# A change to a kernel

A Trainium2 kernel in raw Bass. Each change is traced through the code before it is run; then its result is given, and at the end why.

## The inputs

From the reference program:

~~~python
kernel_name = 'mk_prb_d2_jaxref_r8_6b1a92'
~~~

The reference program's inputs, by name, type and shape:

~~~text
L0_attn_hidden_states: float32 [2, 1024, 256]
L0_attn_W_qkvz: float32 [256, 12288]
L0_attn_W_ba: float32 [256, 64]
L0_attn_conv_w: float32 [8192, 4]
L0_attn_dt_bias: float32 [32]
L0_attn_A_log: float32 [32]
L0_attn_norm_w: float32 [128]
L0_attn_W_out: float32 [4096, 256]
L0_ffn_W_r: float32 [8, 256]
L0_ffn_b_r: float32 [8]
L0_ffn_W1: float32 [1024, 256]
L0_ffn_b1: float32 [1024]
L0_ffn_W2: float32 [256, 1024]
L0_ffn_b2: float32 [256]
L0_ffn_A1: float32 [8, 8, 256]
L0_ffn_B1: float32 [8, 1024, 8]
L0_ffn_A2: float32 [8, 8, 1024]
L0_ffn_B2: float32 [8, 256, 8]
L1_attn_Wq: float32 [16, 256]
L1_attn_Wk: float32 [16, 256]
L1_attn_Wog: float32 [256, 256]
L1_attn_Wig: float32 [256, 256]
L1_attn_Wo: float32 [256, 256]
L1_attn_g_norm_w: float32 [256]
L1_ffn_w_gate: float32 [256, 1024]
L1_ffn_w_up: float32 [256, 1024]
L1_ffn_w_down: float32 [1024, 256]
~~~

## The kernel

This version passes the check below. Parts that the changes do not touch are left out, as marked.

~~~python
from contextlib import ExitStack, contextmanager
import concourse.bass as bass
from concourse import mybir
F32 = mybir.dt.float32
U32 = mybir.dt.uint32
ALU = mybir.AluOpType
ACT = mybir.ActivationFunctionType
AX = mybir.AxisListType
P = 128
B, T, D = 2, 1024, 256
KT = D // P
C = T // P
NT = B * C
HK, HV, DK = 16, 32, 128
U = 4
# ... lines 16 to 22 left out
class Step:
# ... lines 24 to 29 left out
    def at(self, scale=1, add=0):
        return self.count(scale * self.off + add, scale * SLOTS)
    def done(self, back=0):
        return self.at(1, 1 - back)
    def pairs(self, scale=1, add=0):
        return self.count(scale * (self.off // 2) + add, scale * SLOTS // 2)
    def head(self, scale=1, add=0):
        return self.count(scale * (self.off // C) + add, scale * SLOTS // C)
# ... lines 38 to 40 left out
    def back(self, lag):
        return Step(self.i, self.k - lag)
# ... lines 43 to 45 left out
def phase_semaphores(nc):
    held = []
    def new(name):
        held.append(nc.alloc_semaphore(name))
        return held[-1]
    yield new
    nc.clear_and_free_semaphores(held)
    nc.all_engine_barrier()
def masks(nc, ctx):
# ... lines 55 to 61 left out
    made = ctx.enter_context(nc.semaphore("masks_made"))
# ... lines 63 to 78 left out
def delta_rule(nc, ins, m, acc, xn, xnT, gates):
    S_P, S_S, S_F, S_L, S_D, S_E = 0, 1, 2, 5, 6, 7
    RING = 4
    with ExitStack() as ctx:
# ... lines 83 to 102 left out
        N = [sb(f"N{r}", [P, U, P]) for r in range(RING)]
        attn = [sb(f"attn{r}", [P, U, P]) for r in range(RING)]
        kd = [sb(f"kd{r}", [P, U, P]) for r in range(RING)]
        vb = [sb(f"vb{r}", [P, U, P]) for r in range(RING)]
        Tp = [sb(f"Tp{r}", [P, 2, U, 64]) for r in range(2)]
        Wp = [sb(f"Wp{r}", [P, 2, U, 64]) for r in range(2)]
        Wf = sb("Wf", [P, U, P])
# ... lines 110 to 117 left out
        Xs64 = sb("Xs64", [P, U, 64])
        S = sb("S", [P, U, P])
# ... lines 120 to 128 left out
        bank = [ctx.enter_context(nc.psum_tensor(f"bank{i}", [P, 512], F32)) for i in range(8)]
        bU = [b[:].rearrange("p (u n) -> p u n", u=U) for b in bank]
        bB = [b[:].rearrange("p (b n) -> p b n", b=B) for b in bank]
        bH = [b[:, 0:256].rearrange("p (u n) -> p u n", u=U) for b in bank]
        bG = [b[:, 256:512].rearrange("p (u n) -> p u n", u=U) for b in bank]
# ... lines 134 to 148 left out
        (x16_mm, w1_mm, w2_mm, w3_mm, x64_mm, w64_mm) = (ev(n) for n in (
            "x16_mm", "w1_mm", "w2_mm", "w3_mm", "x64_mm", "w64_mm"))
        (xs_rdy, w1_rdy, w2_rdy, w3_rdy, t64_rdy, xs64_rdy, w64_rdy) = (ev(n) for n in (
            "xs_rdy", "w1_rdy", "w2_rdy", "w3_rdy", "t64_rdy", "xs64_rdy", "w64_rdy"))
# ... lines 153 to 177 left out
        def ends(eng, s, sem, t, back=0):
            if s.i is None:
                wait(eng, sem, min(t.done(back), STEPS))
        def held(eng, val):
            if not isinstance(val, int):
                eng.to_reg(val)
            return val
        def wait(eng, sem, val):
            if not (isinstance(val, int) and val <= 0):
                eng.wait_ge(sem, val)
# ... lines 188 to 193 left out
        with nc.Block() as block:
            @block.sync
            def _(sp):
# ... lines 197 to 205 left out
                def weights(s):
# ... lines 207 to 209 left out
                    if t.c == 0:
                        free = held(sp, t.at(1, -1))
# ... lines 212 to 218 left out
                    if t.c == 1:
                        free = held(sp, t.at(1, -1))
# ... lines 221 to 225 left out
                    if t.c == 5:
                        free = held(sp, t.at(1, -5))
# ... lines 228 to 230 left out
                    if t.c == 7:
                        free = held(sp, t.at(1, -7))
# ... lines 233 to 235 left out
                def base_out(s):
# ... lines 237 to 239 left out
                    rows, made, before, sent, solved = (held(sp, v) for v in (
                        t.pairs(ROWS, ROWS), t.pairs(1, 1), t.pairs(32), t.pairs(16, 16), t.at(1, -2)))
# ... lines 242 to 244 left out
                    wait(sp, t_in, before)
# ... lines 246 to 249 left out
                    wait(sp, w_in, before)
# ... lines 251 to 262 left out
                def dump(s):
# ... lines 264 to 266 left out
                    made, read, sent, free = (held(sp, v) for v in (t.done(), t.pairs(16), t.at(16, 16), t.pairs()))
# ... lines 268 to 270 left out
                    sp.dma_start(units(nd, U * (t.c % 2), U), N[t.c % RING][:]).then_inc(n_out, 16)
# ... lines 272 to 284 left out
            def _(pool):
                pool.memset(conv[0][:], 0.0).then_inc(setup, 1)
                pool.memset(S[:], 0.0)
                pool.memset(Wf[:], 0.0)
# ... lines 289 to 313 left out
                def derive(s):
# ... lines 315 to 318 left out
                    made, free = held(pool, t.done()), held(pool, t.done(6))
# ... lines 320 to 367 left out
                def base_start(t):
                    read, sent = held(pool, t.pairs(16, 16)), held(pool, t.pairs(16))
# ... lines 370 to 376 left out
                    pool.wait_ge(base_in, t.pairs(2, 1))
                    pool.memset(Tb[:].rearrange("p i c -> p (i c)")[:, ::17], 1.0).then_inc(base_in, 1)
                    pool.wait_ge(base_in, t.pairs(2, 2))
                def base_row(t, j):
                    tmp = btmp[:, 0:(15 - j) * j].rearrange("p (i c) -> p i c", c=j)
                    if j > 1:
                        pool.wait_ge(row_rdy, t.pairs(ROWS, j - 1))
# ... lines 384 to 386 left out
                    pool.wait_ge(tmp_rdy, t.pairs(ROWS, j))
# ... lines 388 to 395 left out
                def base_rest(s):
# ... lines 397 to 400 left out
                        base_row(t, j)
                    pool.wait_ge(m["made"], 2)
                    pool.wait_ge(row_rdy, t.pairs(ROWS, ROWS))
                    pool.tensor_copy(Wb[:], Tb[:].rearrange("p i c -> p c i")).then_inc(base_rdy, 1)
                def norm_scale(s):
                    c = last_chunk(s, S_E + 1)
                    if c is None or c >= C:
                        return
                    two = slice(2 * c, 2 * c + 2)
                    pool.wait_ge(ln_mv, c + 1)
                    pool.tensor_scalar(lrs[:, two], lmv[:, two, 1], LN_EPS, None, ALU.add).then_inc(ln_ve, 1)
                    pool.wait_ge(ln_ve, c + 1)
                    pool.tensor_tensor(lrs[:, two], lrs[:, two], mhalf[:, 0:2], ALU.pow).then_inc(ln_rs, 1)
                def body(s):
                    derive(s)
                    causal(s)
                    halo(s)
                    base_rest(s)
                    step_gates(s)
                    out_scale(s)
                    base_first(s)
                    norm_scale(s)
                pipeline(pool, body)
            @block.tensor
            def _(pe):
                pe.wait_ge(setup, 4)
                def state_in(s):
                    t = s.back(S_D)
                    if not t.live:
                        return
                    wait(pe, S_rdy, t.done(1))
                    wait(pe, gT_rdy, t.done(2))
                    ends(pe, s, o_rdy, t, 1)
                    for j, done in enumerate((ks_mm, qs_mm)):
                        for b in range(B):
                            i = pe.matmul(bB[6 + j][:, b], chunk(kq_of(t), t, j, b),
                                          S[:, 2 * b:2 * b + 2, :].rearrange("p v n -> p (v n)"), start=True, stop=True)
                        i.then_inc(done, 1)
                def x16(s):
                    t = s.back(S_L)
# ... lines 441 to 450 stand in the diff
                    i.then_inc(x16_mm, 1)
                def w1(s):
                    t = s.back(S_L)
# ... lines 454 to 464 stand in the diff
                    i.then_inc(w1_mm, 1)
                def w2(s):
                    t = s.back(S_L)
                    if not t.live:
                        return
                    done = held(pe, t.done())
                    pe.wait_ge(m["made"], 2)
                    wait(pe, w1_rdy, done)
                    for u in range(U):
                        for h in (slice(0, 64), slice(64, P)):
                            i = pe.matmul(bH[5][h, u], Xs[h, u, :], Wk[0][h, u, :], start=True, stop=True)
                    i.then_inc(w2_mm, 1)
                def w3(s):
                    t = s.back(S_L)
                    if not t.live:
                        return
                    done = held(pe, t.done())
                    pe.wait_ge(m["made"], 2)
                    wait(pe, w2_rdy, done)
                    for u in range(U):
                        pe.matmul(bG[4][0:64, u], Wk[1][0:64, u, :], Xs[0:64, u, :], start=True, stop=True)
                    for u in range(U):
                        for h in (slice(0, 64), slice(64, P)):
# ... lines 488 to 502 stand in the diff
                    if not t.live:
# ... lines 504 to 513 stand in the diff
                    if not t.live:
                        return
                    y = kq_of(t)
                    wait(pe, y_rdy, t.pairs(2, 1))
                    wait(pe, kd_rdy, t.done(1))
                    for j in range(2):
                        for b in range(B):
                            i = pe.transpose(bU[2][:, 2 * j + b], chunk(y, t, j, b), m["ident"][:])
                    i.then_inc(kq_tp, 1)
                    wait(pe, N_rdy, t.done(1))
                    wait(pe, attn_rdy, t.done(1))
                    for b in range(B):
                        i = pe.matmul(bB[3][:, b], chunk(y, t, 0, b), y[:, :, b, (t.c % 2) * P:(t.c % 2 + 1) * P],
                                      start=True, stop=True)
                    i.then_inc(gram_mm, 1)
                    pe.wait_ge(gtri_rdy, t.done())
                    wait(pe, zz_rdy, t.done(4))
                    ends(pe, s, araw_rdy, t, -1)
                    pe.matmul(bank[1][:], m["gt"][:], gtri[:].rearrange("p u n -> p (u n)"), start=True,
                              stop=True).then_inc(dt_mm, 1)
                def values(s):
                    t = s.back(S_F)
                    if not t.live:
                        return
                    wait(pe, y_rdy, t.pairs(2, 2))
                    wait(pe, acc_rdy, t.done(6))
                    ends(pe, s, braw_rdy, t, -1)
                    for b in range(B):
                        for v in range(2):
                            i = pe.transpose(bU[0][:, 2 * b + v], chunk(yv, t, v, b), m["ident"][:])
                    i.then_inc(v_tp, 1)
                def project(s, j):
                    t = s.back(S_P)
                    if not t.live:
                        return
                    w = wv if t.c % 2 else wkq
                    if t.c % 2:
                        pe.wait_ge(wv_in, t.head(32, 32))
                    else:
                        pe.wait_ge(wkq_in, t.head(64, 64))
                    if j:
                        wait(pe, vb_rdy, t.done(2))
                        ends(pe, s, braw_rdy, t, 1)
                    else:
                        wait(pe, exp_rdy, t.done(2))
                        ends(pe, s, araw_rdy, t, 1)
                    q = t.c // 2
                    for k in range(KT):
                        i = pe.matmul(bank[1 - j][:], w[:, k, j * P:(j + 1) * P],
                                      xnT[:, k, q * 512:(q + 1) * 512].rearrange("p (c b n) -> p b c n", c=2, b=B),
                                      start=(k == 0), stop=(k == KT - 1))
                    i.then_inc(pb_mm if j else pa_mm, 1)
                def zproj(s):
                    t = s.back(S_L)
# ... lines 568 to 570 left out
                    wait(pe, araw_rdy, min(t.done(-S_L), STEPS) if t.i is None else t.done(-S_L))
                    ends(pe, s, exp_rdy, t, S_F - S_L)
# ... lines 573 to 579 left out
                def solve(s):
# ... lines 581 to 584 left out
                    pe.wait_ge(w64_rdy, t.done())
                    for u in range(U):
                        i = pe.matmul(bU[6][:, u], Wf[:, u, :], R[:, u, :], start=True, stop=True)
                    i.then_inc(u_mm, 1)
                def apply(s):
# ... lines 590 to 593 left out
                    pe.wait_ge(oq_rdy, t.done())
                    for u in range(U):
                        i = pe.matmul(bU[7][:, u], kd[t.c % RING][:, u, :], Us[:, u, :], start=True, stop=True)
                    i.then_inc(up_mm, 1)
                    for u in range(U):
                        i = pe.matmul(bU[6][:, u], attn[t.c % RING][:, u, :], Us[:, u, :], start=True, stop=True)
                    i.then_inc(au_mm, 1)
                def gated_tp(s):
                    t = s.back(S_E)
                    if not t.live:
                        return
                    pe.wait_ge(gatn_rdy, t.done())
                    wait(pe, o_rdy, min(t.done(-1), STEPS) if t.i is None else t.done(-1))
                    for u in range(U):
                        i = pe.transpose(bU[6][:, u], gatn[:, u, :], m["ident"][:])
                    i.then_inc(g_tp, 1)
                def project_out(s):
                    t = s.back(S_E)
                    if not t.live:
                        return
                    pe.wait_ge(gT_rdy, t.done())
                    wait(pe, wo_in, t.head(16, 16))
                    wait(pe, braw_rdy, min(t.done(-S_E), STEPS) if t.i is None else t.done(-S_E))
                    ends(pe, s, vb_rdy, t, S_F - S_E)
                    ends(pe, s, acc_rdy, t, 1)
                    for h in range(2):
                        for v in range(2):
                            i = pe.matmul(bB[0][:, h], gT[:, 2 * h + v, :], wout[:, v, :], start=(v == 0), stop=(v == 1))
                    i.then_inc(out_mm, 1)
                def norm_tp(s):
                    c = last_chunk(s, S_E + 3)
                    if c is None or c >= C:
                        return
                    pe.wait_ge(ln_xn, c + 1)
                    pe.wait_ge(kd_rdy, STEPS)
                    if c:
                        pe.wait_ge(ln_out, c)
                    for k in range(KT):
                        for h in range(2):
                            i = pe.transpose(bU[2][:, 2 * k + h], xn[:, 2 * c + h, k * P:(k + 1) * P], m["ident"][:])
# ... lines 634 to 651 stand in the diff
                    norm_tp(s)
                pipeline(pe, body)
            @block.scalar
            def _(act):
                act.wait_ge(setup, 4)
                act.wait_ge(nw_in, 16)
                def silu(s):
                    t = s.back(S_S)
                    if not t.live:
                        return
                    wait(act, tap_a[0], t.done())
                    wait(act, tap_b[0], t.done())
                    if t.c % 2:
                        wait(act, v_tp, t.at(1, -1))
                    else:
                        wait(act, qs_mm, t.at(1, -6))
                    y = yv if t.c % 2 else kq_of(t)
                    act.activation(y[:], conv[t.c % 2][:], ACT.Tanh, scale=0.5).then_inc(tanh_rdy, 1)
                def ztanh(s):
                    t = s.back(S_D)
                    if not t.live:
                        return
                    act.wait_ge(z_mm, t.done())
                    wait(act, gat_rdy, t.done(1))
                    act.activation(zz[:], bB[1], ACT.Tanh, scale=0.5).then_inc(zt_rdy, 1)
                def from_state(s):
                    t = s.back(S_D)
                    if not t.live:
                        return
                    act.wait_ge(qs_mm, t.done())
                    wait(act, o_rdy, t.done(1))
                    for u in range(U):
                        i = act.activation(oq[:, u, :], bU[7][:, u], ACT.Copy, scale=gs[t.c][:, GAM, u:u + 1])
                    i.then_inc(oq_rdy, 1)
                def norms(s):
                    t = s.back(S_F)
                    if not t.live:
                        return
                    act.wait_ge(kq_tp, t.done())
                    for q in range(4):
# ... lines 692 to 698 left out
                    wait(act, N_rdy, t.done(1))
                    wait(act, attn_rdy, t.done(1))
                    act.activation(ET[:], bU[1], ACT.Exp).then_inc(exp_rdy, 1)
                def kdec(s):
                    t = s.back(S_F)
                    if not t.live:
                        return
                    act.wait_ge(gs_rdy, t.done())
                    wait(act, up_mm, t.done(RING))
                    for u in range(U):
                        i = act.activation(kd[t.c % RING][:, u, :], bU[2][:, u // 2], ACT.Copy, scale=gs[t.c][:, DEC, u:u + 1])
                    i.then_inc(kd_rdy, 1)
                def vscale(s):
                    t = s.back(S_F)
                    if not t.live:
                        return
                    act.wait_ge(v_tp, t.done())
                    act.wait_ge(der_rdy, t.done())
                    wait(act, R_rdy, t.done(RING))
                    for u in range(U):
                        i = act.activation(vb[t.c % RING][:, u, :], bU[0][:, u], ACT.Copy,
                                           scale=ty[t.c][:, VS, u // 2:u // 2 + 1])
                    i.then_inc(vb_rdy, 1)
                def squares(s):
                    t = s.back(S_D)
                    if not t.live:
                        return
                    act.wait_ge(gat_rdy, t.done())
                    for u in range(U):
                        i = act.activation(junkg[:, u, :], gat[:, u, :], ACT.Square, accum_out=ty[t.c][:, SSG, u:u + 1])
                    i.then_inc(ssg_rdy, 1)
                def evac(s, j):
                    t = s.back(S_P)
                    if not t.live:
                        return
                    h = t.c % 2
                    act.wait_ge(pb_mm if j else pa_mm, t.done())
                    act.wait_ge(halo_rdy, t.done())
                    wait(act, y_rdy, t.done(2))
                    act.activation(raw[h][:, j, :, 3:], bB[1 - j], ACT.Copy)
# ... lines 739 to 749 stand in the diff
                        return
                    act.wait_ge(g_tp, t.done())
                    for b in range(B):
                        i = act.activation(gT[:].rearrange("p (h v) (b n) -> p b v h n", h=2, b=B)[:, b],
                                           bank[6][:, 256 * b:256 * b + 256].rearrange("p (v h n) -> p v h n", v=2, h=2),
                                           ACT.Copy, scale=nw[:, 0:1])
                    i.then_inc(gT_rdy, 1)
                def normed(s):
                    t = s.back(S_E)
                    if not t.live:
                        return
                    act.wait_ge(sc_rdy, t.done())
                    for u in range(U):
                        i = act.activation(gatn[:, u, :], gat[:, u, :], ACT.Copy, scale=ty[t.c][:, SC, u:u + 1])
                    i.then_inc(gatn_rdy, 1)
                def norm_ev(s):
                    c = last_chunk(s, S_E + 3)
                    if c is None or c >= C:
                        return
                    act.wait_ge(ln_tp, c + 1)
                    act.activation(xnT[:, :, 256 * c:256 * c + 256], bank[2][:].rearrange("p (k n) -> p k n", k=KT),
                                   ACT.Copy).then_inc(ln_out, 1)
                def body(s):
# ... lines 773 to 787 stand in the diff
            @block.vector
            def _(dve):
                dve.wait_ge(setup, 4)
                for h in (slice(0, 64), slice(64, P)):
                    i = dve.tensor_copy(mkP[h], mkX[h, h])
                i.then_inc(setup, 1)
                dve.wait_ge(setup, 5)
                def add_w64(s):
                    t = s.back(S_D)
# ... lines 797 to 803 stand in the diff
                        return
                    dve.wait_ge(out_mm, t.done())
                    a = acc[:, 2 * t.c:2 * t.c + 2, :].rearrange("p b d -> p (b d)")
                    dve.tensor_tensor(a, a, bank[0][:], ALU.add).then_inc(acc_rdy, 1)
                def norm_stats(s):
                    c = last_chunk(s, S_E + 1)
                    if c is None or c >= C:
                        return
                    dve.wait_ge(acc_rdy, STEPS - C + c + 1)
                    for n in (2 * c, 2 * c + 1):
                        i = dve.bn_stats(lst[:, n, :], acc[:, n, :])
                    i.then_inc(ln_st, 1)
                    dve.wait_ge(ln_st, c + 1)
                    for n in (2 * c, 2 * c + 1):
                        i = dve.bn_aggr(lmv[:, n, :], lst[:, n, :])
                    i.then_inc(ln_mv, 1)
                def norm_apply(s):
                    c = last_chunk(s, S_E + 2)
                    if c is None or c >= C:
                        return
                    dve.wait_ge(ln_rs, c + 1)
                    for n in (2 * c, 2 * c + 1):
                        i = dve.tensor_scalar(xn[:, n, :], acc[:, n, :], lmv[:, n:n + 1, 0], lrs[:, n:n + 1],
                                              ALU.subtract, ALU.mult)
                    i.then_inc(ln_xn, 1)
                def rhs(s):
                    t = s.back(S_D)
                    if not t.live:
                        return
                    dve.wait_ge(ks_mm, t.done())
                    dve.wait_ge(vb_rdy, t.done())
                    wait(dve, u_mm, t.done(1))
                    for u in range(U):
                        i = dve.scalar_tensor_tensor(out=R[:, u, :], in0=bU[6][:, u], scalar=gs[t.c][:, NGAM, u:u + 1],
                                                     in1=vb[t.c % RING][:, u, :], op0=ALU.mult, op1=ALU.add)
                    i.then_inc(R_rdy, 1)
                def gate(s):
                    t = s.back(S_D)
                    if not t.live:
                        return
# ... lines 844 to 846 left out
                def xev16(s):
                    t = s.back(S_L)
# ... lines 849 to 852 left out
                    dve.tensor_tensor(Xs[:], bH[5], mkP[:].unsqueeze(1).broadcast_to([P, U, 64]), ALU.mult
                                      ).then_inc(xs_rdy, 1)
                def add_w1(s):
                    t = s.back(S_L)
# ... lines 857 to 859 left out
                    dve.tensor_tensor(Wk[0][:], Wp[t.c // 2 % 2][:, t.c % 2], bH[4], ALU.add).then_inc(w1_rdy, 1)
                def add_w2(s):
                    t = s.back(S_L)
                    if not t.live:
                        return
                    dve.wait_ge(w2_mm, t.done())
                    dve.tensor_tensor(Wk[1][:], Wp[t.c // 2 % 2][:, t.c % 2], bH[5], ALU.add).then_inc(w2_rdy, 1)
                def add_w3(s):
                    t = s.back(S_L)
                    if not t.live:
                        return
                    W, T = Wp[t.c // 2 % 2], Tp[t.c // 2 % 2][0:64, t.c % 2]
                    dve.wait_ge(w3_mm, t.done())
                    dve.tensor_tensor(T, T, bG[4][0:64], ALU.add).then_inc(t64_rdy, 1)
                    wait(dve, u_mm, t.done(1))
                    for h in (slice(0, 64), slice(64, P)):
                        i = dve.tensor_tensor(Wf[h, :, h], W[h, t.c % 2], bH[4][h], ALU.add)
                    i.then_inc(w3_rdy, 1)
# ... lines 878 to 886 left out
                def uscale(s):
                    t = s.back(S_D)
                    if not t.live:
                        return
                    dve.wait_ge(u_mm, t.done())
                    wait(dve, au_mm, t.done(1))
                    dve.tensor_tensor(Us[:], bU[6], ty[t.c][:, CC, :].unsqueeze(2).broadcast_to([P, U, P]),
                                      ALU.mult).then_inc(Us_rdy, 1)
                def strict(s):
# ... lines 896 to 901 left out
                    wait(dve, x64_mm, t.done(RING))
                    wait(dve, n_out, t.at(16, 16 - 16 * RING))
                    for u in range(U):
                        i = dve.scalar_tensor_tensor(out=N[t.c % RING][:, u, :], in0=ET[:, u, :],
# ... lines 906 to 908 left out
                def attention(s):
# ... lines 910 to 913 left out
                    wait(dve, au_mm, t.done(RING))
                    for b in range(B):
                        i = dve.tensor_tensor(attn[t.c % RING][:, 2 * b:2 * b + 2, :], ET[:, 2 * b:2 * b + 2, :],
                                              bB[3][:, b, P:].unsqueeze(1).broadcast_to([P, 2, P]), ALU.mult)
                    i.then_inc(attn_rdy, 1)
                def update(s):
                    t = s.back(S_D)
                    if not t.live:
                        return
                    dve.wait_ge(up_mm, t.done())
                    for u in range(U):
                        i = dve.scalar_tensor_tensor(out=S[:, u, :], in0=S[:, u, :], scalar=gs[t.c][:, GLAST, u:u + 1],
                                                     in1=bU[7][:, u], op0=ALU.mult, op1=ALU.add)
                    i.then_inc(S_rdy, 1)
                def output(s):
                    t = s.back(S_D)
                    if not t.live:
                        return
                    dve.wait_ge(au_mm, t.done())
                    dve.wait_ge(oq_rdy, t.done())
                    wait(dve, gatn_rdy, t.done(1))
                    dve.tensor_tensor(gat[:], oq[:], bU[6], ALU.add).then_inc(o_rdy, 1)
                    dve.wait_ge(o_rdy, t.done())
                    dve.wait_ge(zz_rdy, t.done())
                    dve.tensor_tensor(gat[:].rearrange("p u n -> p (u n)"), gat[:].rearrange("p u n -> p (u n)"),
                                      zz[:].rearrange("p b n -> p (b n)"), ALU.mult).then_inc(gat_rdy, 1)
                def taps(s, j):
                    t = s.back(S_P)
                    if not t.live:
                        return
                    h = t.c % 2
                    cw = cv if h else ckq
                    done = tap_b if j else tap_a
                    dve.wait_ge(braw_rdy if j else araw_rdy, t.done())
                    for k in (2, 1, 0):
                        if k < 2:
                            dve.wait_ge(done[k + 1], t.done())
                        dve.scalar_tensor_tensor(out=conv[h][:, j], in0=raw[h][:, j, :, k:k + 256],
                                                 scalar=cw[:, j, k:k + 1], in1=conv[h][:, j], op0=ALU.mult,
                                                 op1=ALU.add).then_inc(done[k], 1)
# ... lines 954 to 972 stand in the diff
                pipeline(dve, body)
E8, RK, FFN = 8, 8, 1024
ER, FT = E8 * RK, FFN // P
GA = ER + E8
def routed_tiles(nc, ctx):
    sb = lambda n, sh, d=F32: ctx.enter_context(nc.sbuf_tensor(n, sh, d))
    return {
        "w1T": sb("w1T", [P, KT, FFN]), "w2A": sb("w2A", [P, FT, D + ER]), "b1c": sb("b1c", [P, FT]),
        "b2r": sb("b2r", [P, D]), "b1a": sb("b1a", [P, FFN]), "b1d": sb("b1d", [P, FFN]), "b2m": sb("b2m", [P, D]),
        "topw": sb("f_topw", [P, NT]), "wsum": sb("f_ws", [P, NT]), "sel": sb("f_sel", [P, NT, 2, E8]),
        "z1T": sb("f_z1T", [P, NT * P]), "rb": sb("f_rb", [P, NT * P]),
        "xnS": sb("xnS", [P, KT, NT * P]),
        "wba": sb("wba", [P, KT, 4 * HK]), "dtb": sb("dtb", [P, HV]), "alog": sb("alog", [P, HV]),
    }
def front(nc, ins, m, l2, r, x, xn, xnT):
    xnS = r["xnS"]
    w1T, w2A, b1c, b2r, b1a, b1d, b2m, topw, wsum, sel, z1T, rb = (r[k] for k in (
        "w1T", "w2A", "b1c", "b2r", "b1a", "b1d", "b2m", "topw", "wsum", "sel", "z1T", "rb"))
    OUT = ("Wog", "Wig", "Wo")
    with ExitStack() as ctx:
        tmp = lambda n, sh, d=F32: ctx.enter_context(nc.sbuf_tensor(n, sh, d))
        sem = ctx.enter_context(phase_semaphores(nc))
        w1 = tmp("w1", [P, FT, D])
        w2 = tmp("w2", [P, KT, FFN])
        a1 = tmp("a1", [ER, D])
        a2 = tmp("a2", [ER, FFN])
        wr = tmp("wr", [E8, D])
        b1s = tmp("b1s", [FT, P])
        brr = tmp("brr", [P, E8])
        b1l = tmp("b1l", [P, E8, FT, RK])
        b2l = tmp("b2l", [P, E8, KT, RK])
        b1w = tmp("b1w", [P, FT, 2, ER])
        b2w = tmp("b2w", [P, KT, 2, ER])
        wqk = tmp("wqk", [32, D])
        ww = {k: tmp("w_" + k, [P, KT, D]) for k in OUT}
        arT = tmp("arT", [P, KT, GA])
        ii = tmp("iota_i", [P, E8], mybir.dt.int32)
        iota = tmp("iota_e", [P, E8])
        sameb = tmp("sameb", [P, P])
        stats = tmp("ln_stats", [P, NT, 6])
# ... lines 1013 to 1027 left out
        x_in, low_in, small_in, w1_in, w2_in, out_in, rest_in = (sem("in_" + n) for n in (
            "x", "low", "small", "w1", "w2", "out", "rest"))
# ... lines 1030 to 1036 left out
        with nc.Block() as block:
            @block.sync
            def _(sp):
# ... lines 1040 to 1049 left out
                sp.dma_start(w1[:], ins["L0_ffn_W1"].rearrange("(t p) d -> p t d", p=P)).then_inc(w1_in, 16)
                sp.dma_start(w2[:], ins["L0_ffn_W2"].rearrange("(t p) f -> p t f", p=P)).then_inc(w2_in, 16)
# ... lines 1052 to 1103 left out
            def _(pe):
# ... lines 1105 to 1124 left out
                def first(g, k, h):
                    t = bank(g)
                    pe.wait_ge(w1_in, 16)
                    for q in range(4):
                        i = pe.transpose(t[:, q * P:(q + 1) * P], w1[:, 4 * h + q, k * P:(k + 1) * P], m["ident"][:])
                    i.then_inc(group_tp, 1)
                def second(g, k, h):
                    t = bank(g)
                    pe.wait_ge(w2_in, 32)
                    for q in range(4):
                        i = pe.transpose(t[:, q * P:(q + 1) * P], w2[:, k, (4 * h + q) * P:(4 * h + q + 1) * P], m["ident"][:])
# ... lines 1136 to 1190 left out
            def _(act):
# ... lines 1192 to 1196 left out
                act.activation(arT[:], t[:, 0:KT * GA].rearrange("p (k n) -> p k n", k=KT), ACT.Copy)
                act.activation(l2["wqkT"][:], t[:, 160:224].rearrange("p (k n) -> p k n", k=KT), ACT.Copy)
                act.activation(b1c[:], t[:, 224:232], ACT.Copy).then_inc(group_out, 1)
                for h in range(2):
                    t = quad(bank(G_LOW + h))
                    into = lambda b, rows: b[rows, :].rearrange("p (n t) -> p t n", t=FT)[:, 4 * h:4 * h + 4]
                    act.activation(into(b1a, slice(0, ER)), t[0:ER], ACT.Copy)
                    act.activation(into(b1d, slice(0, ER)), t[0:ER], ACT.Copy, scale=-1.0)
                    act.activation(into(b1d, slice(ER, P)), t[ER:P], ACT.Copy).then_inc(group_out, 1)
                t = bank(G_LOW + 2)
                act.activation(b2m[:].rearrange("p (n t) -> p t n", t=KT), t[:, 0:D].rearrange("p (t n) -> p t n", t=KT),
                               ACT.Copy).then_inc(group_out, 1)
                for k in range(KT):
                    for h in range(2):
                        t = bank(G_W1 + 2 * k + h)
                        act.activation(w1T[:, k, 512 * h:512 * h + 512], t[:], ACT.Copy).then_inc(group_out, 1)
                for k in range(KT):
                    for h in range(2):
                        t = bank(G_W2 + 2 * k + h)
                        act.activation(w2A[:, 4 * h:4 * h + 4, k * P:(k + 1) * P], quad(t), ACT.Copy).then_inc(group_out, 1)
                t = bank(G_W2 + 4)
                act.activation(w2A[:, :, D:], t[:].rearrange("p (f n) -> p f n", f=FT), ACT.Copy).then_inc(group_out, 1)
                for j, k in enumerate(OUT):
                    t = bank(G_OUT + j)
                    act.activation(l2["wT"][k][:].rearrange("p c n -> p (c n)"), t[:], ACT.Copy).then_inc(group_out, 1)
                for j in range(NQ):
                    for k in range(KT):
                        t = bank(G_XN + KT * j + k)
                        act.activation(xnS[:, k, 512 * j:512 * j + 512], t[:], ACT.Copy).then_inc(group_out, 1)
                act.wait_ge(r_dve, 3)
                act.activation(pr[:], lg[:], ACT.Exp).then_inc(r_exp, 1)
                for j in range(NQ):
                    t = bank(G_Z1 + j)
                    act.activation(z1T[:, 512 * j:512 * j + 512], t[:], ACT.Copy, scale=2.0).then_inc(group_out, 1)
                for j in range(NQ):
                    t = bank(G_END + j)
                    act.activation(rb[:, 512 * j:512 * j + 512], t[:], ACT.Copy).then_inc(group_out, 1)
# ... lines 1234 to 1302 left out
def routed_loop(nc, ins, m, r, x, xn, xnT, gates):
    w1T, w2A, b1c, b2r, b1a, b1d, b2m, topw, wsum, sel, z1T, rb, wba, dtb, alog, xnS = (r[k] for k in (
        "w1T", "w2A", "b1c", "b2r", "b1a", "b1d", "b2m", "topw", "wsum", "sel", "z1T", "rb", "wba", "dtb", "alog", "xnS"))
    with ExitStack() as ctx:
# ... lines 1307 to 1334 left out
        with nc.Block() as block:
# ... lines 1336 to 1404 left out
            def _(act):
                def first(g):
# ... lines 1407 to 1415 left out
                    act.activation(hb[s % 2][:, f, :], psH[:, g % 3, :], ACT.Copy).then_inc(base_rdy, 1)
# ... lines 1417 to 1426 left out
                act.activation(gth[:], ba.rearrange("p n (h q) -> p n h q", q=4)[:, :, :, 0:2], ACT.Tanh, scale=0.5)
# ... lines 1428 to 1431 left out
                act.activation(l1[:], ab[:], ACT.Exp, scale=-1.0).then_inc(act_rdy, 1)
# ... lines 1433 to 1533 left out
def second_layer(nc, ins, m, l2, x, xn, xnT, out):
    DQ, H2 = 16, 64
    F, FT = 1024, 8
    with ExitStack() as ctx:
# ... lines 1538 to 1546 left out
        with ExitStack() as c2:
            tmp = lambda n, sh: c2.enter_context(nc.sbuf_tensor(n, sh, F32))
# ... lines 1549 to 1559 left out
            with nc.Block() as block:
# ... lines 1561 to 1583 left out
                def _(a):
                    a.wait_ge(dve_s, 2)
                    a.activation(q[:], q[:], ACT.Exp)
                    a.activation(k[:], k[:], ACT.Tanh, scale=0.5).then_inc(act_s, 1)
# ... lines 1588 to 1593 left out
                    a.activation(ex[:, 0], v(0), ACT.Exp, scale=-1.0)
                    a.activation(ex[:, 1], v(0), ACT.Exp)
                    a.activation(ex[:, 2], v(1), ACT.Exp, scale=-1.0)
                    a.activation(ex[:, 3], v(2), ACT.Exp, scale=-1.0).then_inc(act_s, 1)
                    a.wait_ge(pe_s, 3)
                    a.activation(GL[:], psg[0:2 * DQ, 0:NT], ACT.Exp, scale=-1.0).then_inc(act_s, 1)
# ... lines 1600 to 1631 left out
        at = sb("at", [P, P])
        S = sb("a_S", [2 * DQ, D])
# ... lines 1634 to 1642 left out
        on = [sb(f"a_on{r}", [P, D]) for r in range(2)]
# ... lines 1644 to 1655 left out
        bG = [ctx.enter_context(nc.psum_tensor(f"t_G{i}", [P, 512], F32)) for i in range(2)]
        bU, bH, bY, bT, bA, bO = (ctx.enter_context(nc.psum_tensor("t_" + i, [P, 512], F32)) for i in (
            "U", "H", "Y", "T", "A", "O"))
# ... lines 1659 to 1665 left out
        a_rdy, c_rdy, w_rdy, w2_rdy, w3_rdy, k_rdy, hs_rdy = (sem("sp_" + n) for n in (
            "a_rdy", "c_rdy", "w_rdy", "w2_rdy", "w3_rdy", "k_rdy", "hs_rdy"))
# ... lines 1668 to 1671 left out
        def wait(eng, s, val):
            if val > 0:
                eng.wait_ge(s, val)
        with nc.Block() as block:
# ... lines 1676 to 1695 left out
            def _(pe):
# ... lines 1697 to 1704 left out
                def gate(n, i):
                    wait(pe, hg_rdy[i], n)
                    for c in range(KT):
                        k = pe.matmul(bG[i][:], xnT[:, c, n * P:(n + 1) * P], wg[:, c, i * 512:(i + 1) * 512],
# ... lines 1709 to 1748 left out
                def hidden_tp(n, i):
# ... lines 1750 to 1754 left out
                    for t in range(4):
                        f = 4 * i + t
                        k = pe.transpose(bH[:, t * P:(t + 1) * P], h2[n % 2][:, f * P:(f + 1) * P], m["ident"][:])
# ... lines 1758 to 1790 left out
            def _(s):
                s.wait_ge(init, 1)
                def tanh_out(n):
                    s.wait_ge(go_mm, n + 1)
                    wait(s, sg_rdy, n)
                    s.activation(tho[:], bO[:, 0:D], ACT.Tanh, scale=0.5).then_inc(tho_rdy, 1)
                def final_ev(n):
                    s.wait_ge(f_tp, n + 1)
                    wait(s, y_mm, n)
                    s.activation(fT[:].rearrange("p c n -> p (c n)"), bT[:, 0:D], ACT.Copy).then_inc(fT_rdy, 1)
                def tanh(n, i):
                    s.wait_ge(g_mm[i], n + 1)
                    wait(s, hg_rdy[i], n)
                    s.activation(th[:, i, :], bG[i][:], ACT.Tanh, scale=0.5).then_inc(th_rdy[i], 1)
                def rows_ev(n):
# ... lines 1806 to 1808 left out
                    s.activation(qmT[:], bT[0:DQ, 0:P], ACT.Copy)
                    s.activation(kmT[:], bT[0:DQ, P:2 * P], ACT.Copy)
                    s.activation(qBT[:], bT[0:2 * DQ, 2 * P:3 * P], ACT.Copy).then_inc(t_rdy, 1)
                def o_ev(n):
                    s.wait_ge(o_mm, n + 1)
                    wait(s, on_rdy, n - 1)
                    s.activation(os_[n % 2][:], bO[:, 0:D], ACT.Copy).then_inc(o_rdy, 1)
                    wait(s, s1_rdy, n - 1)
                    s.activation(sq[:], bO[:, 0:D], ACT.Square, accum_out=ss[n % 2][:, 0:1]).then_inc(ss_rdy, 1)
                def o_tev(n):
                    s.wait_ge(oT_tp, n + 1)
                    wait(s, go_mm, n)
                    s.activation(oT[:].rearrange("p c n -> p (c n)"), bT[:, 0:D], ACT.Copy).then_inc(oT_rdy, 1)
# ... lines 1822 to 1826 left out
                def hidden_ev(n, i):
                    s.wait_ge(h_tp[i], n + 1)
                    wait(s, y_mm, n - 1)
                    s.activation(hT[n % 2][:, 4 * i:4 * i + 4, :].rearrange("p t n -> p (t n)"), bH[:],
                                 ACT.Copy).then_inc(hTa_rdy[i], 1)
# ... lines 1832 to 1850 left out
            def _(v):
# ... lines 1852 to 1874 left out
                def hidden(n, i):
                    v.wait_ge(th_rdy[i], n + 1)
                    wait(v, h_rdy[i], n)
                    v.scalar_tensor_tensor(out=hg[:, i, :], in0=th[:, i, :], scalar=1.0, in1=bG[i][:], op0=ALU.add,
# ... lines 1879 to 1893 left out
                def sparsify(n):
                    v.wait_ge(a_rdy, 2 * n + 2)
                    wait(v, w3_rdy, n)
# ... lines 1897 to 1907 left out
                    v.tensor_tensor(wins[:, :, 3:4], wins[:, :, 3:4], d3[:], ALU.subtract).then_inc(w3_rdy, 1)
                    v.wait_ge(w3_rdy, n + 1)
# ... lines 1910 to 1980 left out
_OUT = (B, T, D)
# ... lines 1982 to 1996 left out
~~~

## The check

Each version is built for the chip and then run in the instruction-level simulator with its race detector on. The run must end, and the outputs must be finite and agree with the reference within bounds. A version can fail by a data race, a semaphore race, a deadlock, NaN or inf, wrong values, a read of memory that it has not written, or a refusal by the build. The simulator fills memory that was never written with NaN and refuses most reads of bytes that still belong to an earlier tile.

## Change 1, to the kernel above

~~~diff
--- before.py
+++ after.py
@@ -441,10 +441,9 @@
                     if not t.live:
                         return
                     T, Nt = Tp[t.c // 2 % 2][:, t.c % 2], N[t.c % RING]
-                    loaded, before = held(pe, t.pairs(32, 32)), held(pe, t.done(1))
+                    loaded = held(pe, t.pairs(32, 32))
                     pe.wait_ge(m["made"], 2)
                     wait(pe, t_in, loaded)
-                    wait(pe, xs64_rdy, before)
                     for u in range(U):
                         for h in (slice(0, 64), slice(64, P)):
                             i = pe.matmul(bH[5][h, u], Nt[h, u, h], T[h, u, :], start=True, stop=True)
@@ -454,11 +453,10 @@
                     if not t.live:
                         return
                     W = Wp[t.c // 2 % 2][:, t.c % 2]
-                    loaded, before, done = held(pe, t.pairs(32, 32)), held(pe, t.done(1)), held(pe, t.done())
+                    loaded, done = held(pe, t.pairs(32, 32)), held(pe, t.done())
                     pe.wait_ge(m["made"], 2)
                     wait(pe, w_in, loaded)
                     wait(pe, xs_rdy, done)
-                    wait(pe, w64_rdy, before)
                     for u in range(U):
                         for h in (slice(0, 64), slice(64, P)):
                             i = pe.matmul(bH[4][h, u], Xs[h, u, :], W[h, u, :], start=True, stop=True)
@@ -488,15 +486,16 @@
                             i = pe.matmul(bH[4][h, u], Xs[h, u, :], Wk[1][h, u, :], start=True, stop=True)
                     i.then_inc(w3_mm, 1)
                 def x64(s):
-                    t = s.back(S_L)
+                    t = s.back(S_L + 1)
                     if not t.live:
                         return
                     T = Tp[t.c // 2 % 2][:, t.c % 2]
                     done = held(pe, t.done())
                     pe.wait_ge(m["made"], 2)
                     wait(pe, t64_rdy, done)
+                    wait(pe, w3_rdy, done)
                     for u in range(U):
-                        i = pe.matmul(bH[5][64:, u], N[t.c % RING][0:64, u, 64:], T[0:64, u, :], start=True, stop=True)
+                        i = pe.matmul(bG[4][64:, u], N[t.c % RING][0:64, u, 64:], T[0:64, u, :], start=True, stop=True)
                     i.then_inc(x64_mm, 1)
                 def w64(s):
                     t = s.back(S_L + 1)
@@ -504,10 +503,9 @@
                         return
                     done = held(pe, t.done())
                     pe.wait_ge(m["made"], 2)
-                    wait(pe, w3_rdy, done)
                     wait(pe, xs64_rdy, done)
                     for u in range(U):
-                        i = pe.matmul(bH[4][0:64, u], Xs64[64:, u, :], Wf[64:, u, 64:], start=True, stop=True)
+                        i = pe.matmul(bG[4][0:64, u], Xs64[64:, u, :], Wf[64:, u, 64:], start=True, stop=True)
                     i.then_inc(w64_mm, 1)
                 def front(s):
                     t = s.back(S_F)
@@ -634,18 +632,18 @@
                     i.then_inc(ln_tp, 1)
                 def body(s):
                     state_in(s)
-                    w64(s)
+                    x64(s)
                     x16(s)
                     front(s)
+                    w64(s)
+                    w1(s)
+                    project(s, 0)
                     solve(s)
-                    w1(s)
+                    w2(s)
+                    values(s)
                     apply(s)
-                    values(s)
-                    w2(s)
-                    project(s, 0)
+                    project(s, 1)
                     w3(s)
-                    project(s, 1)
-                    x64(s)
                     gated_tp(s)
                     zproj(s)
                     project_out(s)
@@ -739,11 +737,11 @@
                     act.activation(conv[h][:, j], bB[1 - j], ACT.Copy,
                                    scale=(cv if h else ckq)[:, j, 3:4]).then_inc(braw_rdy if j else araw_rdy, 1)
                 def xev64(s):
-                    t = s.back(S_L)
+                    t = s.back(S_L + 1)
                     if not t.live:
                         return
                     act.wait_ge(x64_mm, t.done())
-                    act.activation(Xs64[64:], bH[5][64:], ACT.Copy, scale=-1.0).then_inc(xs64_rdy, 1)
+                    act.activation(Xs64[64:], bG[4][64:], ACT.Copy, scale=-1.0).then_inc(xs64_rdy, 1)
                 def gtev(s):
                     t = s.back(S_E)
                     if not t.live:
@@ -773,15 +771,15 @@
                     silu(s)
                     ztanh(s)
                     from_state(s)
+                    xev64(s)
                     norms(s)
                     expo(s)
                     normed(s)
+                    evac(s, 0)
+                    vscale(s)
                     kdec(s)
-                    vscale(s)
-                    evac(s, 0)
+                    evac(s, 1)
                     squares(s)
-                    evac(s, 1)
-                    xev64(s)
                     gtev(s)
                     norm_ev(s)
                 pipeline(act, body)
@@ -797,7 +795,7 @@
                     if not t.live:
                         return
                     dve.wait_ge(w64_mm, t.done())
-                    dve.tensor_copy(Wf[0:64, :, 64:], bH[4][0:64]).then_inc(w64_rdy, 1)
+                    dve.tensor_copy(Wf[0:64, :, 64:], bG[4][0:64]).then_inc(w64_rdy, 1)
                 def accumulate(s):
                     t = s.back(S_E + 1)
                     if not t.live:
@@ -954,19 +952,19 @@
                 def body(s):
                     accumulate(s)
                     rhs(s)
-                    add_w64(s)
                     gate(s)
                     xev16(s)
                     silu(s)
-                    uscale(s)
+                    add_w64(s)
                     add_w1(s)
                     strict(s)
+                    uscale(s)
+                    add_w2(s)
                     update(s)
-                    add_w2(s)
                     output(s)
-                    add_w3(s)
                     attention(s)
                     taps(s, 0)
+                    add_w3(s)
                     taps(s, 1)
                     norm_apply(s)
                     norm_stats(s)
~~~

### Trace

1. Hunks in order.
 - x16: drops the wait on `xs64_rdy`; writes `bH[5]` (bank 5, columns 0-255).
 - w1: drops the wait on `w64_rdy`; writes `bH[4]` (bank 4, columns 0-255, all partitions).
 - x64: lag 5 becomes 6, output `bH[5][64:]` becomes `bG[4][64:]`, and a wait on `w3_rdy` is added.
 - w64: drops `w3_rdy`; output becomes `bG[4][0:64]` (bank 4, columns 256-511).
 - PE body: x64 goes second, w64 follows front, and w1, w2, w3, solve, values and project are reordered.
 - xev64: lag 6, reads `bG[4][64:]`. ACT body: xev64 comes before norms; evac, vscale and kdec are reordered.
 - add_w64: reads `bG[4][0:64]`. DVE body: add_w64 follows silu, uscale follows strict, add_w2 comes before update, add_w3 follows taps 0.

2. x16 without `xs64_rdy`. The old wait protected `bH[5][64:]` until xev64 had read it. Now bank 5 holds only x16 and w2 output among the printed users. Could x16(c) overwrite w2(c-1) data? w3(c-1) sits earlier on PE and has `wait(pe, w2_rdy, done)`, and add_w2 increments `w2_rdy` after its read. `Xs` belongs to xev16, which follows x16. This closes.

3. Chunk numbers in a middle step, s = 20: x64, w64, solve and apply handle chunk 14; x16, w1, w2 and w3 handle chunk 15; front handles 18; project handles 20. In step 5, x16 handles chunk 0 and x64 is not live; in step 6, x64 handles chunk 0. At the tail, x64 and w64 take the last chunk in the same step, at the lag w64 already had.

4. Operands of x64(14). `T` is finished by add_w3(14) in step 19, and `wait(pe, t64_rdy, done)` covers it. N slot 14 % 4 = 2 is next written by strict(18), also in step 20. Strict has `wait(dve, x64_mm, t.done(RING))`, which asks for count 15, that is x64(14). x64 is second on PE and depends only on step-19 DVE work, so there is no cycle and no overwrite. The Tp reload by `base_out` uses `solved` on left-out lines; nothing there can be decided. Partitions 0-63 feeding output partitions 64-127 are the same operands' placement as before, at a legal start of 64.

5. Bank 4 before x64. add_w3 reads `bG[4][0:64]` and `bH[4][h]`; the second read includes partitions 64-127. x64 waits on `w3_rdy`, so both reads have ended. Then w64(14) waits on `xs64_rdy`, so the ACT read of `bG[4][64:]` has ended as well. w64 reads `Wf`, and x64, earlier on PE, already waited for `w3_rdy` of the same chunk. `Xs64` is not rewritten by xev64(15) until x64(15), which follows w64(14) on PE; the Trainium skill says matmuls start and complete in program order. All of this closes.

6. w1(15) directly after w64(14). The PE order is `w64(s)`, `w1(s)`. The waits left in w1 are `m["made"]`, `w_in` and `xs_rdy`. `xs_rdy` for 15 comes from xev16, which stands before silu and add_w64 in the DVE body. Then DVE runs
 `dve.wait_ge(w64_mm, t.done())`
 `dve.tensor_copy(Wf[0:64, :, 64:], bG[4][0:64])`.
 Question: does anything order that read of chunk 14 with `pe.matmul(bH[4][h, u], Xs[h, u, :], W[h, u, :] ...)` of chunk 15?

7. Byte view first: the read takes columns 256-511 of partitions 0-63, the write takes columns 0-255. The bytes are disjoint, and `start=True` clears bits, not data. No value is lost on that account.

8. Bank view: both are in bank 4. w1 writes both halves, so it writes quadrants 0 and 1, the quadrants add_w64 reads. The Trainium skill's PSUM page states that a TensorE write and a VectorE access to one bank and quadrant collide even at disjoint columns, and that the hardware neither arbitrates nor stalls.

9. Looking for an order by another route. From add_w64 to w1: `w64_rdy` is next waited on by PE in solve, `pe.wait_ge(w64_rdy, t.done())`, which now follows w1 and project 0. `xs_rdy` of 15 is raised before add_w64 on DVE. `w_in` belongs to the loads of W and is not a per-chunk signal from add_w64. From w1 to add_w64: DVE needs `w64_mm` of 14, which the last w64 matmul raises before w1 issues. `w1_mm` is awaited only in add_w1, after add_w64. No path exists either way.

10. Timing in step 20: once w64(14) ends, DVE can start its copy if silu is over, and PE can start w1 if xev16 is over. Both gates are commonly open by then, since xev16 and silu come before add_w64 and front comes before w64. Silu running late could put w1 wholly before the copy, so the overlap in time is likely but not on every schedule. The lack of order is on every schedule, from the first step where w64 and w1 are both live (step 6, w64 of chunk 0 and w1 of chunk 1).

11. Other bank 4 writers. w2 writes bank 5. w3(15) writes bank 4 after solve(14), which waited for `w64_rdy`, and after `w2_rdy`, which implies `w1_rdy`. Only w1 is exposed.

12. Deadlock check. project 0 waits for `exp_rdy` of chunk 18. ACT reaches expo after xev64 and norms; x64 and front are ahead of project 0 on PE. vscale(18) needs values(18), which is before project 1. project 1 needs `vb_rdy` of 18, and vscale stands between evac 0 and kdec, before evac 1. apply needs uscale, which follows strict; strict needs front and x64. w3 needs add_w2, which follows uscale; uscale needs solve, earlier on PE. update and output need apply, ahead of w3. add_w3 needs w3, and taps 0 before it needs evac 0. No cycle shows.

13. Remaining reuse. `Wf` upper block: add_w64(14) follows rhs(14), which waits for `u_mm` of 13, so solve(13) has read it. add_w3(15) waits for `u_mm` of 14. Bank 2: front of the next step waits for `kd_rdy`. Bank 0: project 1 waits for `vb_rdy`, project_out for `braw_rdy`. Bank 1: front waits for `zz_rdy`, project 0 for `exp_rdy`, zproj for `araw_rdy`. These close.

14. Forecast: the data values appear sound and no cycle is seen. The fault found is the unordered pair w1(c+1) writing and add_w64(c) reading bank 4, quadrants 0 and 1, left open by removing `wait(pe, w64_rdy, before)` while add_w64 stays in that bank. A PSUM bank conflict is the expected first failure; the remaining doubt is that the bytes are disjoint and a schedule may keep the two apart.

Verdict before the run: it fails with a data race (chance of passing: 32 in 100).

### Result

The version failed with a data race.

~~~text
PsumBankConflict: PSUM bank conflict (core 0): PE WRITE(bank4) and the earlier PE WRITE(bank4) both use PSUM bank 4, partitions 0-31, and nothing orders them: the earlier instruction is PE instruction #739 and engine PE is only synchronized with PE instructions through #728. PSUM collision: two Tensor Engine matmuls from different row tiles (stationary operands at SBUF partitions 64 and 0, tiling mode 64x64) write the same PSUM bank quadrant (partitions 0-63 and 0-63) without ordering. The PE array runs different row tiles of one tiling mode concurrently; on trn2 this is NRT error 1004 (PSUM_COLLISION) at 4 or more fp32 columns per matmul and silently wrong sums at 1-2 columns.
Prior Instruction I-5476 :  PE Matmult out=[dt.float32@bank4_set+448:[[512, 64], [1, 64]]] in=[dt.float32@Wf_set+33216:[[512, 64], [1, 64]], dt.float32@Xs64_set+16576:[[256, 64], [1, 64]]] start_tensor_calc=True stop_tensor_calc=True tile_size=(64, 64) tile_position=(64, 0)  update:S[w64_mm]++1
Current Instruction I-5480 :  PE Matmult wait:S[xs_rdy]>=2 out=[dt.float32@bank4_set:[[512, 64], [1, 64]]] in=[dt.float32@Wp0_set+256:[[512, 64], [1, 64]], dt.float32@Xs_set:[[256, 64], [1, 64]]] start_tensor_calc=True stop_tensor_calc=True tile_size=(64, 64) tile_position=(0, 0) 
~~~

## Trying a fix

The message names two TensorE writes, not the write and VectorE read of steps 6 to 9. The prior one is the last matmul of `w64`: stationary `Xs64[64:]`, row tile 64, output `bG[4][0:64]`. The current one is the first of `w1` (`xs_rdy` >= 2, chunk 1): stationary `Xs[0:64]`, row tile 0, output `bH[4][0:64]`. Both write bank 4, partitions 0-63, and queue order does not separate different row tiles of one tiling mode. Change 1 put `w1` behind `w64` and deleted `wait(pe, w64_rdy, before)`. A repair must make `w1` wait for a completion that follows `w64`. Restoring that wait does so and also covers `add_w64`'s read from step 6. Elsewhere `w3` to `x64` is ordered by `w3_rdy`, and `x64` to `w1` by `xs64_rdy` in `w64`.

~~~diff
--- before.py
+++ after.py
@@ -454,8 +454,9 @@
                         return
                     W = Wp[t.c // 2 % 2][:, t.c % 2]
-                    loaded, done = held(pe, t.pairs(32, 32)), held(pe, t.done())
+                    loaded, before, done = held(pe, t.pairs(32, 32)), held(pe, t.done(1)), held(pe, t.done())
                     pe.wait_ge(m["made"], 2)
                     wait(pe, w_in, loaded)
                     wait(pe, xs_rdy, done)
+                    wait(pe, w64_rdy, before)
                     for u in range(U):
                         for h in (slice(0, 64), slice(64, P)):
~~~

`w64_mm` of chunk c releases `add_w64`, whose `w64_rdy` then releases `w1` of chunk c+1, so both the matmul write and the VectorE read end first. `add_w64` stands before `add_w1` on VectorE and needs only `w64`, earlier on TensorE, so no printed cycle arises. The remaining risk is a second fault behind left-out lines, likely the reload of `Tp` now that `x64` runs one step later. Chance of passing: 80 in 100.

The patched version passed the check.

The run confirms that the restored wait cures the fault. By the printed lines it also orders the read of `add_w64` before `w1`; the wait dropped from `x16` stays out. "must make `w1` wait" is too strong: another bank also separates them. "put `w1` behind `w64`" is inexact: `w1` already stood behind `w64` in the passing kernel, and change 1 moved `solve` from between them. "needs only `w64`" is false: `accumulate`, `rhs`, `gate`, `xev16` and `silu` precede `add_w64`. The `Tp` risk rested on left-out lines. The patched version was not run on a chip.

## Why change 1 failed

In the passing kernel the deleted wait, and `pe.wait_ge(w64_rdy, t.done())` in `solve`, which there stood before `w1`, held `w1` back until `w64` was done and copied out. The rule comes from the message and from the Trainium skill's PSUM page, on bank collisions: different row tiles of one tiling mode may not write one bank and quadrant together. A chip can be harmed: where the two writes run together at 64 columns per matmul, both sources give error 1004.

The trace in hindsight. The forecast was right. Steps 6 to 10 and 14 found the bank, the deleted wait and the step in which the two chunks first meet, but paired `w1` with the read of `add_w64`, not with the write of `w64`.

Step 9 is false in "which the last w64 matmul raises before w1 issues": `w64_mm` rises when that matmul completes, and in the failing version nothing makes `w1` wait for it. Step 10 repeats the slip where it lets PE start `w1` only "once w64(14) ends".

Step 14's "unordered pair w1(c+1) writing and add_w64(c) reading" is a second fault, not reported by the failing run. Step 4 left the `Tp` reload to left-out lines; the pass of the patched version settles it for the simulator only. Its "depends only on step-19 DVE work" is too narrow: `state_in`, ahead of `x64` on the Tensor Engine, also waits for `gT_rdy`, which ScalarE raises.

To carry over. When a change reorders matmuls of different row tiles of one tiling mode or takes away a wait between them, compare their output bank and quadrants with each other, not only with the reading engine: queue order on the Tensor Engine does not separate row tiles of one tiling mode.
